# A change to a kernel

A Trainium2 kernel in raw Bass. Each change is traced through the code before it is run; then its result is given, and at the end why.

## The inputs

From the reference program:

~~~python
kernel_name = 'mk_xattn_ffn_d2_seqx_r8_1f18a5'
~~~

The reference program's inputs, by name, type and shape:

~~~text
x: float32 [8, 128, 128]
ctx_768: float32 [8, 128, 96]
L0_xattn_Wq: float32 [128, 128]
L0_xattn_bq: float32 [128]
L0_xattn_Wkv: float32 [256, 96]
L0_xattn_bkv: float32 [256]
L0_xattn_Wo: float32 [128, 128]
L0_xattn_bo: float32 [128]
L0_ffn_router_w: float32 [8, 128]
L0_ffn_expert_fc: float32 [8, 128, 512]
L0_ffn_expert_proj: float32 [8, 128, 512]
L1_xattn_Wq: float32 [128, 128]
L1_xattn_bq: float32 [128]
L1_xattn_Wk: float32 [96, 128]
L1_xattn_bk: float32 [128]
L1_xattn_Wv: float32 [96, 128]
L1_xattn_bv: float32 [128]
L1_xattn_Wo: float32 [128, 128]
L1_xattn_bo: float32 [128]
L1_ffn_Wg: float32 [128, 8]
L1_ffn_bg: float32 [8]
L1_ffn_W1: float32 [8, 128, 256]
L1_ffn_b1: float32 [8, 256]
L1_ffn_W2: float32 [8, 256, 128]
L1_ffn_b2: float32 [8, 128]
~~~

## The kernel

This version passes the check below. Parts that the changes do not touch are left out, as marked.

~~~python
import concourse.bass as bass
from concourse import mybir
from contextlib import ExitStack
import math
B, L, D = 8, 128, 128
M, DC = 128, 96
H, DH = 16, 8
E = 8
F0, F1 = 4 * D, 2 * D
N = B * L
P = 128
C0, C1 = F0 // P, F1 // P
HB = B // 2
HT = (N // 2 + E * (P - 1)) // P
TILES = 2 * HT
XS_PARTS = [(0, 2), (2, 6), (6, HT)]
SCALE = float(DH) ** -0.5
CLAMP = 10000.0 / SCALE
TEMP = 5.0
LAG = 4
YR = 4
VLAG = LAG + 1
STEPS = 2 * B + LAG + 3
PTR = 8
TRR = 4
FLOOR = 2.0 ** -96
FLOOR_SHIFT = -CLAMP + 96 * math.log(2.0) / SCALE
GATE_EPS = 1e-9
LN_EPS = 1e-5
A_COLS = dict(wk=512, wv=128, bk=4, bv=1, bq=4, wq=512)
R_COLS = dict(wo0=128, bo0=128, rw=8, wk=512, wv=128, wq=512, bq=4, bk=4, bv=1, wo1=128, bo1=128,
              wg=8, bg=8)
A_FIRST = 512 + 128 + 4 + 1
def columns(sizes):
    at, out = 0, {}
    for name, n in sizes.items():
        out[name] = (at, at + n)
        at += n
    return out, at
A_AT, A_N = columns(A_COLS)
R_AT, R_N = columns(R_COLS)
def build(nc, x_in, ctx_in, wa_in, wr_in, fc_in, proj_in, w1_in, w2_in, b2_in, out):
    fp32, bf16, i32 = mybir.dt.float32, mybir.dt.bfloat16, mybir.dt.int32
    ALU, ACT, AX = mybir.AluOpType, mybir.ActivationFunctionType, mybir.AxisListType.X
    AXY = mybir.AxisListType.XY
    slots_x = [nc.dram_tensor(f"slots_x{h}", (HT * P, D), fp32, kind="Internal").ap() for h in range(2)]
    slots_y = [nc.dram_tensor(f"slots_y{h}", (HT * P, D), fp32, kind="Internal").ap() for h in range(2)]
    ctx = ExitStack()
    with ctx:
        def sb(name, shape, dt=fp32):
            return ctx.enter_context(nc.sbuf_tensor(name, shape, dt))
        def sem(name):
            return ctx.enter_context(nc.semaphore(name))
# ... lines 54 to 56 left out
        before = sb("before", [P, P], bf16)
# ... lines 58 to 72 left out
        def wcol(layer, name):
            if layer == 0 and name in A_AT:
                lo, hi = A_AT[name]
                return wa[:, lo:hi]
            lo, hi = R_AT[name + str(layer) if name in ("wo", "bo") else name]
            return wr[:, lo:hi]
        xr = sb("xr", [P, B, D])
        xn = sb("xn", [P, B, D])
        xT = sb("xT", [P, N])
        q4 = sb("q4", [P, 4, N])
        k4 = sb("k4", [P, 4, N])
        vaug = sb("vaug", [P, B, H, 32])
        work = sb("work", [P, 4096])
        work2 = sb("work2", [P, 2048])
        mx = sb("mx", [P, B, H])
        mT = sb("mT", [H, TRR, L])
        PT = sb("PT", [P, PTR, 512])
# ... lines 90 to 92 left out
        OT = sb("OT", [P, B, L])
# ... lines 94 to 130 left out
        gsum = sb("gsum", [P, B])
        gates = sb("gates", [P, B, E])
        gT = sb("gT", [E, B, L])
        hT = work2[:].rearrange("p (h c n) -> p h c n", h=2, c=C1)
        ps = ctx.enter_context(nc.psum_tensor("ps", [P, 8, 512], fp32))
        s_x, s_ctx, s_wa, s_wq, s_wr = sem("s_x"), sem("s_ctx"), sem("s_wa"), sem("s_wq"), sem("s_wr")
        s_fc, s_b2, s_zero = sem("s_fc"), sem("s_b2"), sem("s_zero")
        s_w12 = [sem(f"s_w12_{e}") for e in range(E)]
        scattered = [sem(f"scattered{h}") for h in range(2)]
        pool_const = sem("pool_const")
        dve_const = sem("dve_const")
        dve_chain, act_chain, pool_chain = sem("dve_chain"), sem("act_chain"), sem("pool_chain")
        ln_var, ln_rstd, ln_norm, ln_tr, ln_xT = (sem(n) for n in ("ln_var", "ln_rstd", "ln_norm", "ln_tr", "ln_xT"))
        bo_added = sem("bo_added")
        k_ps, k_sb, v_ps, v_sb, q_ps, q_sb = (sem(n) for n in ("k_ps", "k_sb", "v_ps", "v_sb", "q_ps", "q_sb"))
        guard_in, guard_cnt, guard_tot, nan_known, ot_guarded = (
            sem(n) for n in ("guard_in", "guard_cnt", "guard_tot", "nan_known", "ot_guarded"))
        s_ps, s_top, top_clip, m_ps, m_sb = (sem(n) for n in ("s_ps", "s_top", "top_clip", "m_ps", "m_sb"))
        t_row = [sem(f"t_row{i}") for i in range(TRR)]
        st_ps, p_clamp = sem("st_ps"), sem("p_clamp")
        o_ps, o_sb, t_ps, att_sb, a_ps, ot_sb, y_ps = (
            sem(n) for n in ("o_ps", "o_sb", "t_ps", "att_sb", "a_ps", "ot_sb", "y_ps"))
        lg_ps, oh_rdy, cum_ps, slot_rdy, eid_rdy = (
            sem(n) for n in ("lg_ps", "oh_rdy", "cum_ps", "slot_rdy", "eid_rdy"))
        xsT_ps, xsT_sb, fc_rdy, h_ps, h_relu, h_sq, yt_ps, yt_sb = (
            sem(n) for n in ("xsT_ps", "xsT_sb", "fc_rdy", "h_ps", "h_relu", "h_sq", "yt_ps", "yt_sb"))
        lg1_ps, lg1_sub, lg1_exp, gates_rdy, gT_ps, gT_sb, b2_ps, b2_added = (
            sem(n) for n in ("lg1_ps", "lg1_sub", "lg1_exp", "gates_rdy", "gT_ps", "gT_sb", "b2_ps", "b2_added"))
        up_ps, hT_rdy, dn_ps, x_exp = (sem(n) for n in ("up_ps", "hT_rdy", "dn_ps", "x_exp"))
        s_out = sem("s_out")
        xs_in = [[sem(f"xs_in{h}_{i}") for i in range(len(XS_PARTS))] for h in range(2)]
        b_done = sem("b_done")
        y_out = [sem(f"y_out{i}") for i in range(YR)]
        moe_added = sem("moe_added")
        gathered = [sem(f"gathered{b}") for b in range(B)]
        CONSTS = 6
        SB = lambda l, j: 4 * B * l + j + 1
        BB = lambda l, b: l * B + b + 1
        y_bank = lambda layer, half: (2, 1 if layer == 0 else 7)[half]
        o_step = lambda b: VLAG + 2 * b + (3 if VLAG % 2 and 2 * b + 8 <= 2 * B else 2)
        Q_STEP = {4: (4,), 5: (5,), 6: (6, 7)}
        QS = lambda layer, i: 4 * layer + i
        FLIP = 2 * (1 - LAG % 2)
        K_BANK = [[0, 1, 2, 3, 4, 5, 6, 3], [0, 2, 1, 2, 3, 4, 5, 6]]
        Q_BANK = [[5, 6, 7, 3], [2, 6, 7, 0]]
        V_BANK = [[5, 6], [3, 4]]
        LN_BANK = [[4, 4], [1, 2], [0, None], [0, 6]]
        LG_BANK = (1, 7)
        GT_BANK = (6, 7)
        UP_BANK = ((3, 4), (5, 0))
        DN_BANK = (1, 2)
        ROUTE = 0
        H_BANK, XT_BANK, Y_BANK = (3, 4), 5, 1
        RING = [{}, {}]
        for layer in range(2):
            for n in range(STEPS):
                m = n - LAG
                if layer == 1 and n == 8:
                    for i in range(4, 8):
                        RING[1]["q", i] = len(RING[1])
                if 0 <= m < 2 * B:
                    RING[layer]["st", 2 * m] = len(RING[layer])
                if 0 <= m < 2 * B:
                    RING[layer]["st", 2 * m + 1] = len(RING[layer])
                if layer == 0:
                    for i in Q_STEP.get(n, ()):
                        RING[0]["q", i] = len(RING[0])
                if layer == 1 and n == 7:
                    RING[1]["ln"] = len(RING[1])
                if layer == 1 and n == 10:
                    RING[1]["guard"] = len(RING[1])
        ring_at = lambda layer, what: 3 + RING[layer][what] % 3
        ring_no = lambda layer, what: len(RING[0]) * layer + RING[layer][what] + 1
        XT_NO = lambda k, half: 2 * k + half + 1 - (k == 3)
        block = ctx.enter_context(nc.Block())
        @block.sync
        def _(sp):
            sp.dma_start(ctxT[:], ctx_in).then_inc(s_ctx, 16)
            sp.dma_start(wa[:, 0:A_FIRST], wa_in[:, 0:A_FIRST]).then_inc(s_wa, 16)
            sp.dma_start(wa[:, A_FIRST:A_N], wa_in[:, A_FIRST:A_N]).then_inc(s_wq, 16)
            sp.dma_start(wr[:], wr_in).then_inc(s_wr, 16)
            sp.dma_start(proj[:], proj_in).then_inc(s_fc, 16)
            sp.dma_start(b2[:], b2_in).then_inc(s_b2, 16)
            sp.wait_ge(pool_const, CONSTS)
            for h in range(2):
                sp.dma_start(slots_x[h].rearrange("(t p) d -> p t d", p=P),
                             zeros[:].unsqueeze(1).to_broadcast([P, HT, D])).then_inc(s_zero, 16)
            sp.dma_start(fc[:], fc_in).then_inc(s_fc, 16)
            def shift_rows(layer):
                for b in range(B):
                    sp.wait_ge(m_sb, BB(layer, b))
                    sp.dma_start(q4[DH:P:32, :, L * b:L * b + L], mT[:, b % TRR, :]).then_inc(t_row[b % TRR], 16)
                    if layer == 1 and b >= 1:
                        expert_weights(b - 1)
            def expert_weights(e):
                sp.dma_start(w1[:, e, :], w1_in[:, e, :]).then_inc(s_w12[e], 16)
                sp.dma_start(w2[:, e], w2_in[:, e]).then_inc(s_w12[e], 16)
# ... lines 228 to 247 left out
            def link(ins):
                count[0] += 1
                ins.then_inc(pool_chain, 1)
                pool.wait_ge(pool_chain, count[0])
# ... lines 252 to 266 left out
            def rsqrt(k, half):
                pool.wait_ge(ln_var, 2 * k + half + 1)
                sl = slice(4 * half, 4 * half + 4)
                nc.gpsimd.tensor_tensor(rstd[:, sl], ve[:, sl], minus_half[:, sl], ALU.pow).then_inc(ln_rstd, 1)
            def add_bo(layer, half):
                pool.wait_ge(s_wr, 16)
                pool.wait_ge(ln_norm, 4 * layer + half + 1)
                sl = slice(4 * half, 4 * half + 4)
                nc.gpsimd.tensor_tensor(xr[:, sl, :], xr[:, sl, :],
                                        wcol(layer, "bo").unsqueeze(1).to_broadcast([P, 4, D]),
                                        ALU.add).then_inc(bo_added, 1)
# ... lines 278 to 282 left out
            def scatter(h):
                pool.wait_ge(slot_rdy, h + 1)
                pool.wait_ge(ln_norm, 3 + h)
                for b in range(HB * h, HB * h + HB):
                    pool.indirect_dma_start(slots_x[h], bass.IndirectOffsetOnAxis(slot_i[:, b:b + 1], 0),
                                            xn[:, b, :], None).then_inc(scattered[h], 16)
            def gather(h):
                for i in range(YR):
                    pool.wait_ge(y_out[i], 16 * ((HT * (h + 1) + YR - 1 - i) // YR))
                for b in range(HB * h, HB * h + HB):
                    pool.indirect_dma_start(yg[:, b, :], None, slots_y[h],
                                            bass.IndirectOffsetOnAxis(slot_i[:, b:b + 1], 0)).then_inc(gathered[b], 16)
# ... lines 295 to 321 left out
        def _(act):
            act.dma_start(xr[:], x_in.rearrange("(b t) d -> t b d", t=L)).then_inc(s_x, 16)
            count = [0]
            def link(ins):
                count[0] += 1
                ins.then_inc(act_chain, 1)
                act.wait_ge(act_chain, count[0])
            def ln_evac(k, half):
                act.wait_ge(ln_tr, 2 * k + half + 1)
                if k == 1 and half == 0:
                    act.wait_ge(q_ps, 8)
                if k == 2:
                    act.wait_ge(lg_ps, half + 1)
                if k == 3 and half == 0:
                    act.wait_ge(q_ps, 16)
                nc.scalar.activation(xT[:, 512 * half:512 * half + 512], ps[:, LN_BANK[k][half], :],
                                     ACT.Copy).then_inc(ln_xT, 1)
            def ln_evac_ring():
                act.wait_ge(ln_tr, 6)
                act.wait_ge(lg_ps, 2)
                nc.scalar.activation(xT[:, 512:1024], ps[:, ring_at(1, "ln"), :], ACT.Copy).then_inc(b_done, 1)
            def keys_evac(layer, i):
                act.wait_ge(k_ps, 8 * layer + i + 1)
                half, k = divmod(i, 4)
                nc.scalar.activation(k4[:, k, 512 * half:512 * half + 512], ps[:, K_BANK[layer][i], :], ACT.Identity,
                                     bias=bk4[:, layer, k:k + 1],
                                     accum_out=qk_sums[:, i:i + 1] if layer else None).then_inc(k_sb, 1)
            def values_evac(half):
                act.wait_ge(v_ps, 2 + half + 1)
                src = ps[:, V_BANK[1][half], :].rearrange("p (q g x) -> p q g x", g=4, x=16)
                dst = vaug[:].rearrange("p b (c j g) x -> p (b c) j g x", c=2, j=2)
                for j in range(2):
                    ins = nc.scalar.activation(dst[:, 8 * half:8 * half + 8, j, :, 8 * j:8 * j + 8],
                                               src[:, :, :, 8 * j:8 * j + 8], ACT.Copy)
                ins.then_inc(v_sb, 1)
            def queries_evac(layer, i):
                act.wait_ge(q_ps, 8 * layer + i + 1)
                half, k = divmod(i, 4)
                nc.scalar.activation(q4[:, k, 512 * half:512 * half + 512], ps[:, Q_BANK[layer][i], :], ACT.Identity,
                                     bias=wcol(layer, "bq")[:, k:k + 1],
                                     accum_out=qk_sums[:, 8 + i:9 + i] if layer else None).then_inc(q_sb, 1)
            def queries_evac_ring(layer, i):
                act.wait_ge(q_ps, 8 * layer + i + 1)
                nc.scalar.activation(q4[:, i % 4, 512:1024], ps[:, ring_at(layer, ("q", i)), :], ACT.Identity,
                                     bias=wcol(layer, "bq")[:, i % 4:i % 4 + 1],
                                     accum_out=qk_sums[:, 8 + i:9 + i] if layer else None).then_inc(b_done, 1)
            def guard_evac():
                act.wait_ge(guard_tot, 1)
                nc.scalar.activation(gsb[:], ps[:, ring_at(1, "guard"), 0:B + 1], ACT.Copy).then_inc(b_done, 1)
            def attention(layer):
                def exp(j):
                    act.wait_ge(st_ps, SB(layer, j))
                    if SB(layer, j) > PTR:
                        act.wait_ge(o_ps, SB(layer, j) - PTR)
                    nc.scalar.activation(PT[:, j % PTR, :], ps[:, ring_at(layer, ("st", j)), :], ACT.Exp,
                                         scale=SCALE).then_inc(b_done, 1)
                def top_evac(b):
                    act.wait_ge(m_ps, BB(layer, b))
                    if BB(layer, b) > TRR:
                        act.wait_ge(t_row[b % TRR], 16 * ((BB(layer, b) - 1) // TRR))
                    nc.scalar.activation(mT[:, b % TRR, :], ps[0:H, 7, 384:512], ACT.Copy).then_inc(m_sb, 1)
                def o_evac(b):
                    act.wait_ge(o_ps, SB(layer, 4 * b + 3))
                    if layer * B + b >= 2:
                        act.wait_ge(t_ps, layer * B + b - 1)
                    nc.scalar.activation(osb[:, b % 2, :], ps[:, 6, 0:256], ACT.Copy).then_inc(o_sb, 1)
                for n in range(STEPS):
                    m = n - LAG
                    if layer == 1 and n == 8:
                        for i in range(4, 8):
                            queries_evac_ring(1, i)
                    if 0 <= m < 2 * B:
                        exp(2 * m)
                    if n % 2 == 0 and 2 <= n <= 2 * B:
                        top_evac(n // 2 - 1)
                    if 0 <= m < 2 * B:
                        exp(2 * m + 1)
                    if layer == 0 and n < 2:
                        keys_evac(0, 4 + 2 * n)
                        keys_evac(0, 5 + 2 * n)
                    if layer == 0 and n == 2:
                        ln_evac(0, 1)
                    if layer == 0:
                        for i in Q_STEP.get(n, ()):
                            queries_evac_ring(0, i)
                    if layer == 1 and n == 7:
                        ln_evac_ring()
                    if layer == 1 and n == 10:
                        guard_evac()
                    b, last = divmod(n - VLAG, 2)
                    if last and 0 <= b < B:
                        o_evac(b)
                    if layer == 0 and n == 17:
                        ln_evac(1, 0)
                    if layer == 0 and n == 16:
                        keys_evac(1, 0)
                    if layer == 0 and 18 <= n <= 20:
                        keys_evac(1, n - 17)
                    if layer == 1 and n < 2:
                        keys_evac(1, 4 + 2 * n)
                        keys_evac(1, 5 + 2 * n)
                    if layer == 1 and n in (2, 3):
                        values_evac(n - 2)
                    if layer == 1 and n == 19:
                        ln_evac(3, 0)
                    if layer == 1 and n == 21:
                        gate_exp(0)
            def gate_exp(half):
                act.wait_ge(lg1_sub, half + 1)
                sl = slice(4 * half, 4 * half + 4)
                nc.scalar.activation(pr[:, sl, :], lg[:, sl, :], ACT.Exp, scale=1.0 / TEMP).then_inc(lg1_exp, 1)
            act.wait_ge(s_wa, 16)
            act.wait_ge(dve_const, 1)
            for i in range(4):
                keys_evac(0, i)
            ln_evac(0, 0)
            for i in range(4):
                queries_evac(0, i)
            attention(0)
            def fc_copy(t):
                expert = act.value_load(eid[0:1, t:t + 1], min_val=0, max_val=E - 1)
                if t >= 2:
                    act.wait_ge(h_ps, t - 1)
                nc.scalar.activation(fcb[:, t % 2, :], fc[:, bass.ds(expert, 1), :].rearrange("p a f -> p (a f)"),
                                     ACT.Copy).then_inc(fc_rdy, 1)
            ln_evac(1, 1)
            act.wait_ge(eid_rdy, 1)
            act.wait_ge(s_fc, 32)
            fc_copy(0)
            fc_copy(1)
            for t in range(TILES):
                act.wait_ge(h_ps, t + 1)
                if t >= 2:
                    act.wait_ge(h_sq, t - 1)
                nc.scalar.activation(hr[:, t % 2, :], ps[:, H_BANK[t % 2], :], ACT.Relu).then_inc(h_relu, 1)
                if t + 2 == HT:
                    act.wait_ge(eid_rdy, 2)
                if t + 2 < TILES:
                    fc_copy(t + 2)
                if t == 20:
                    ln_evac(2, 0)
                if t == 21:
                    queries_evac(1, 0)
                    queries_evac(1, 1)
            queries_evac(1, 2)
            queries_evac(1, 3)
            attention(1)
            def gates_evac(half):
                act.wait_ge(gT_ps, half + 1)
                nc.scalar.activation(gT[:, 4 * half:4 * half + 4, :].rearrange("p b l -> p (b l)"),
                                     ps[0:E, GT_BANK[half], :], ACT.Copy).then_inc(gT_sb, 1)
            for idx in range(2 * E):
                e = idx % E
                act.wait_ge(s_w12[e], 32)
                for c in range(C1):
                    act.wait_ge(up_ps, C1 * idx + c + 1)
                    if idx >= 2:
                        act.wait_ge(dn_ps, idx - 1)
                    nc.scalar.activation(hT[:, idx % 2, c, :], ps[:, UP_BANK[idx % 2][c], :], ACT.Gelu,
                                         bias=w1[:, e, F1 + c:F1 + c + 1]).then_inc(hT_rdy, 1)
                if idx == 3:
                    ln_evac(3, 1)
                if idx == 5:
                    gate_exp(1)
                if idx == 6:
                    gates_evac(0)
                if idx == 11:
                    gates_evac(1)
        @block.vector
        def _(dve):
            count = [0]
            def link(ins):
                count[0] += 1
                ins.then_inc(dve_chain, 1)
                dve.wait_ge(dve_chain, count[0])
            def ln_stats(k, half):
                bs = range(4 * half, 4 * half + 4)
                sl = slice(4 * half, 4 * half + 4)
                for b in bs:
                    ins = nc.vector.bn_stats(stats[:, b, :], xr[:, b, :])
                link(ins)
                for b in bs:
                    ins = nc.vector.bn_aggr(mv[:, b, :], stats[:, b, :])
                link(ins)
                nc.vector.tensor_scalar(ve[:, sl], mv[:, sl, 1], LN_EPS, None, ALU.add).then_inc(ln_var, 1)
            def ln_normalise(k, half):
                dve.wait_ge(ln_rstd, 2 * k + half + 1)
                if k == 2:
                    dve.wait_ge(scattered[half], 16 * HB)
                if k in (1, 3):
                    dve.wait_ge(ln_tr, 2 * k - 1 + half)
                for b in range(4 * half, 4 * half + 4):
                    ins = nc.vector.tensor_scalar(xn[:, b, :], xr[:, b, :], mv[:, b, 0:1], rstd[:, b:b + 1],
                                                  ALU.subtract, ALU.mult)
                ins.then_inc(ln_norm, 1)
            def v_evac(half):
                dve.wait_ge(v_ps, half + 1)
                src = ps[:, V_BANK[0][half], :].rearrange("p (q g x) -> p q g x", g=4, x=16)
                dst = vaug[:].rearrange("p b (c j g) x -> p (b c) j g x", c=2, j=2)
                for j in range(2):
                    ins = nc.vector.tensor_copy(dst[:, 8 * half:8 * half + 8, j, :, 8 * j:8 * j + 8],
                                                src[:, :, :, 8 * j:8 * j + 8])
                ins.then_inc(v_sb, 1)
            def attention(layer):
                def tops(j):
                    dve.wait_ge(s_ps, SB(layer, j))
                    b, g = divmod(j, 4)
                    nc.vector.tensor_reduce(mx[:, b, 4 * g:4 * g + 4], ps[:, j % 3, :].rearrange("p (k m) -> p k m", m=M),
                                            axis=AX, op=ALU.max).then_inc(s_top, 1)
                def clip_tops(b):
                    dve.wait_ge(s_top, SB(layer, 4 * b + 3))
                    link(nc.vector.tensor_scalar(mx[:, b, :], mx[:, b, :], -CLAMP, CLAMP, ALU.max, ALU.min))
                    nc.vector.tensor_scalar(mx[:, b, :], mx[:, b, :], FLOOR_SHIFT, None, ALU.max).then_inc(top_clip, 1)
                def norm(b):
                    dve.wait_ge(t_ps, BB(layer, b))
                    t = ps[:, 7, 0:256].rearrange("p (q x) -> p q x", x=32)
                    link(nc.vector.reciprocal(rc[:, b % 2, :].rearrange("p (q j) -> p q j", j=2), t[:, :, 16:18]))
                    if layer * B + b >= 2:
                        dve.wait_ge(a_ps, layer * B + b - 1)
                    nc.vector.tensor_tensor(
                        att[:, b % 2, :].rearrange("p (q j d) -> p q j d", j=2, d=DH),
                        t[:, :, 0:16].rearrange("p q (j d) -> p q j d", d=DH),
                        rc[:, b % 2, :].rearrange("p (q j) -> p q j", j=2).unsqueeze(3).to_broadcast([P, 8, 2, DH]),
                        ALU.mult).then_inc(att_sb, 1)
                def ot(b):
                    dve.wait_ge(a_ps, BB(layer, b))
                    ins = nc.vector.tensor_scalar(OT[:, b, :], ps[:, 7, 256:384], wcol(layer, "bv"), None, ALU.add)
                    ins.then_inc(ot_sb, 1)
                def guarded(half):
                    dve.wait_ge(ot_sb, BB(1, 4 * half + 3))
                    sl = slice(4 * half, 4 * half + 4)
                    nc.vector.copy_predicated(OT[:, sl, :], nan_any[:, 0:1].unsqueeze(2).to_broadcast([P, 4, L]),
                                              vmean[:, sl].unsqueeze(2).to_broadcast([P, 4, L])).then_inc(ot_guarded, 1)
                def add_and_stats(half):
                    dve.wait_ge(y_ps, 2 * layer + half + 1)
                    dve.wait_ge(bo_added, 2 * layer + half + 1)
                    sl = slice(4 * half, 4 * half + 4)
                    link(nc.vector.tensor_tensor(xr[:, sl, :], ps[:, y_bank(layer, half), :].rearrange("p (b d) -> p b d", b=4),
                                                 xr[:, sl, :], ALU.add))
                    ln_stats(2 * layer + 1, half)
                for n in range(STEPS):
                    if n < 2 * B:
                        tops(2 * n)
                        tops(2 * n + 1)
                    if layer == 0 and n in (2, 3):
                        v_evac(n - 2)
                    if layer == 1 and n == 4:
                        moe_add()
                        ln_stats(2, 1)
                    if layer == 1 and n == 6:
                        ln_normalise(2, 1)
                    if layer == 1 and n == 9:
# ... lines 574 to 607 left out
            def guard_count():
                dve.wait_ge(b_done, ring_no(1, ("q", 7)))
                link(nc.vector.tensor_tensor(tn2[:], qk_sums[:], qk_sums[:], ALU.not_equal))
                nc.vector.tensor_reduce(nan_rows[:], tn2[:], axis=AX, op=ALU.add).then_inc(guard_cnt, 1)
            def guard_means():
                dve.wait_ge(b_done, ring_no(1, "guard"))
                nc.vector.tensor_scalar(vmean[:], gsb[:, 0:B], 1.0 / M, wcol(1, "bv"), ALU.mult, ALU.add).then_inc(nan_known, 1)
                nc.vector.tensor_scalar(nan_any[:], gsb[:, B:B + 1], 0.5, None, ALU.is_gt).then_inc(nan_known, 1)
                dve.wait_ge(nan_known, 2)
            def moe_add():
                for b in range(HB, B):
                    dve.wait_ge(gathered[b], 16)
                    ins = nc.vector.tensor_tensor(xr[:, b, :], xr[:, b, :], yg[:, b, :], ALU.add)
                link(ins)
            def first_max(src, top, onehot, bs=slice(0, B)):
                n = bs.stop - bs.start
                link(nc.vector.tensor_reduce(top[:, bs], src[:, bs, :], axis=AX, op=ALU.max))
                link(nc.vector.tensor_tensor(eq[:, bs, :], src[:, bs, :], top[:, bs].unsqueeze(2).to_broadcast([P, n, E]), ALU.is_equal))
                link(nc.vector.tensor_tensor(eq[:, bs, :], eq[:, bs, :], rank_down[:].unsqueeze(1).to_broadcast([P, n, E]), ALU.mult))
                link(nc.vector.tensor_reduce(lgm[:, bs], eq[:, bs, :], axis=AX, op=ALU.max))
                return nc.vector.tensor_tensor(onehot[:, bs, :], eq[:, bs, :], lgm[:, bs].unsqueeze(2).to_broadcast([P, n, E]), ALU.is_equal)
            def gate_logits(half):
                sl = slice(4 * half, 4 * half + 4)
                dve.wait_ge(lg1_ps, half + 1)
                link(nc.vector.tensor_tensor(lg[:, sl, :], ps[:, LG_BANK[half], 0:32].rearrange("p (b e) -> p b e", e=E),
                                             wcol(1, "bg").unsqueeze(1).to_broadcast([P, 4, E]), ALU.add))
                link(nc.vector.tensor_reduce(m1[:, sl], lg[:, sl, :], axis=AX, op=ALU.max))
                nc.vector.tensor_tensor(lg[:, sl, :], lg[:, sl, :], m1[:, sl].unsqueeze(2).to_broadcast([P, 4, E]),
                                        ALU.subtract).then_inc(lg1_sub, 1)
            def gate_probs(half):
                sl = slice(4 * half, 4 * half + 4)
                dve.wait_ge(lg1_exp, half + 1)
                link(nc.vector.tensor_reduce(gsum[:, sl], pr[:, sl, :], axis=AX, op=ALU.add))
                link(nc.vector.reciprocal(gsum[:, sl], gsum[:, sl]))
                link(nc.vector.tensor_tensor(pr[:, sl, :], pr[:, sl, :], gsum[:, sl].unsqueeze(2).to_broadcast([P, 4, E]), ALU.mult))
            def gate_tops(half):
                sl = slice(4 * half, 4 * half + 4)
                link(first_max(pr, m1, oh2, sl))
                link(nc.vector.scalar_tensor_tensor(p2[:, sl, :], oh2[:, sl, :], -2.0, pr[:, sl, :], ALU.mult, ALU.add))
                link(first_max(p2, m2, gates, sl))
            def gate_values(half):
                sl = slice(4 * half, 4 * half + 4)
                link(nc.vector.tensor_tensor(gates[:, sl, :], gates[:, sl, :], oh2[:, sl, :], ALU.add))
                link(nc.vector.tensor_tensor(gates[:, sl, :], gates[:, sl, :], pr[:, sl, :], ALU.mult))
                link(nc.vector.tensor_tensor(gsum[:, sl], m1[:, sl], m2[:, sl], ALU.add))
                link(nc.vector.tensor_scalar(gsum[:, sl], gsum[:, sl], GATE_EPS, None, ALU.add))
                link(nc.vector.reciprocal(gsum[:, sl], gsum[:, sl]))
                nc.vector.tensor_tensor(gates[:, sl, :], gates[:, sl, :], gsum[:, sl].unsqueeze(2).to_broadcast([P, 4, E]),
                                        ALU.mult).then_inc(gates_rdy, 1)
            def choose(h):
                bs = slice(HB * h, HB * h + HB)
                dve.wait_ge(lg_ps, h + 1)
                link(nc.vector.tensor_copy(lg[:, bs, :], ps[:, ROUTE, 0:E * HB].rearrange("p (b e) -> p b e", e=E)))
                first_max(lg, m1, oh, bs).then_inc(oh_rdy, 1)
            def place_tiles_of_experts(h):
                dve.wait_ge(cum_ps, h + 1)
                link(nc.vector.tensor_scalar(tiles_i[:, h, :], ps[:, ROUTE, 96:104], float(P - 1), None, ALU.add))
                link(nc.vector.tensor_scalar(tiles_i[:, h, :], tiles_i[:, h, :], 7, None, ALU.logical_shift_right))
                link(nc.vector.tensor_copy(tiles_f[:, h, :], tiles_i[:, h, :]))
                link(nc.vector.tensor_tensor(upsel[:, h], upto[:], tiles_f[:, h, :].unsqueeze(1).to_broadcast([P, E, E]), ALU.mult))
            def place_bases(h):
                link(nc.vector.tensor_reduce(ends[:, h, :], upsel[:, h], axis=AX, op=ALU.add))
                link(nc.vector.tensor_tensor(base[:, h, :], ends[:, h, :], tiles_f[:, h, :], ALU.subtract))
                link(nc.vector.tensor_scalar(base[:, h, :], base[:, h, :], float(P), None, ALU.mult))
            def place_slots(h):
                bs = slice(HB * h, HB * h + HB)
                link(nc.vector.tensor_tensor(oh2[:, bs, :], ps[:, ROUTE, 64:96].rearrange("p (b e) -> p b e", e=E),
                                             base[:, h, :].unsqueeze(1).to_broadcast([P, HB, E]), ALU.add))
                link(nc.vector.tensor_tensor(oh2[:, bs, :], oh2[:, bs, :], oh[:, bs, :], ALU.mult))
                link(nc.vector.tensor_reduce(slot_f[:, bs], oh2[:, bs, :], axis=AX, op=ALU.add))
                nc.vector.tensor_copy(slot_i[:, bs], slot_f[:, bs]).then_inc(slot_rdy, 1)
            def place_experts(h):
                link(nc.vector.tensor_tensor(cmp[:, h], ends[:, h, :].unsqueeze(1).to_broadcast([P, HT, E]),
                                             tile_no[:].unsqueeze(2).to_broadcast([P, HT, E]), ALU.is_le))
                ts = slice(HT * h, HT * h + HT)
                link(nc.vector.tensor_reduce(eid_f[:, ts], cmp[:, h], axis=AX, op=ALU.add))
                nc.vector.tensor_scalar(eid[:, ts], eid_f[:, ts], float(E - 1), None, ALU.min).then_inc(eid_rdy, 1)
            def place(h):
                place_tiles_of_experts(h)
                place_bases(h)
                place_slots(h)
# ... lines 689 to 709 left out
            def xsT_evac(t):
                dve.wait_ge(xsT_ps, t + 1)
                if t >= 2:
                    dve.wait_ge(h_ps, t - 1)
                nc.vector.tensor_copy(xsT[:, t % 2, :], ps[:, XT_BANK, 0:P]).then_inc(xsT_sb, 1)
            def y_evac(t):
                dve.wait_ge(yt_ps, t + 1)
                if t >= YR:
                    dve.wait_ge(y_out[t % YR], 16 * (t // YR))
                nc.vector.tensor_copy(ys[:, t % YR, :], ps[:, Y_BANK, 0:D]).then_inc(yt_sb, 1)
# ... lines 720 to 770 left out
        def _(pe):
            mm = nc.tensor.matmul
            def k_proj(layer, i):
                half, k = divmod(i, 4)
                mm(ps[:, K_BANK[layer][i], :], wcol(layer, "wk")[0:DC, P * k:P * k + P],
                   ctxT[:, 512 * half:512 * half + 512], start=True, stop=True).then_inc(k_ps, 1)
            def v_proj(layer, half):
                for i in range(4):
                    b = 4 * half + i
                    ins = mm(ps[:, V_BANK[layer][half], 128 * i:128 * i + 128], ctxT[:, M * b:M * b + M],
                             wcol(layer, "wv")[0:DC, :], start=True, stop=True)
                ins.then_inc(v_ps, 1)
            def ln_transpose(k, half):
                pe.wait_ge(ln_norm, 2 * k + half + 1)
                for i in range(4):
                    ins = nc.tensor.transpose(ps[:, LN_BANK[k][half], 128 * i:128 * i + 128], xn[:, 4 * half + i, :], ident[:])
                ins.then_inc(ln_tr, 1)
            def q_proj(layer, i):
                half, k = divmod(i, 4)
                if k == 0:
                    pe.wait_ge(ln_xT, 4 * layer + half + 1)
                mm(ps[:, Q_BANK[layer][i], :], wcol(layer, "wq")[:, P * k:P * k + P], xT[:, 512 * half:512 * half + 512],
                   start=True, stop=True).then_inc(q_ps, 1)
            def second_half(layer, n):
                if layer == 0 and n == 0:
                    pe.wait_ge(ln_xT, 1)
                    k_proj(0, 4)
                    pe.wait_ge(q_sb, 1)
                    k_proj(0, 5)
                if layer == 0 and n == 1:
                    pe.wait_ge(q_sb, 2)
                    k_proj(0, 6)
                    pe.wait_ge(q_sb, 4)
                    k_proj(0, 7)
                if layer == 0 and n == 2:
                    pe.wait_ge(k_sb, 5)
                    ln_transpose(0, 1)
                    pe.wait_ge(k_sb, 6)
                    v_proj(0, 0)
                if layer == 0 and n == 3:
                    pe.wait_ge(k_sb, 7)
                    v_proj(0, 1)
                if layer == 0:
                    for i in Q_STEP.get(n, ()):
                        query(0, i)
                if layer == 1 and n == 0:
                    k_proj(1, 4)
                    k_proj(1, 5)
                if layer == 1 and n == 1:
                    k_proj(1, 6)
                    pe.wait_ge(q_sb, QS(1, 2))
                    k_proj(1, 7)
                if layer == 1 and n == 2:
                    pe.wait_ge(k_sb, 13)
                    v_proj(1, 0)
                if layer == 1 and n == 3:
                    pe.wait_ge(k_sb, 14)
                    v_proj(1, 1)
                if layer == 1 and n == 7:
                    pe.wait_ge(b_done, ring_no(1, "ln") - 3)
                    pe.wait_ge(ln_norm, 6)
                    for i in range(4):
                        ins = nc.tensor.transpose(ps[:, ring_at(1, "ln"), 128 * i:128 * i + 128], xn[:, 4 + i, :], ident[:])
                    ins.then_inc(ln_tr, 1)
            def query(layer, i):
                pe.wait_ge(b_done, ring_no(layer, ("q", i)) - 3)
                mm(ps[:, ring_at(layer, ("q", i)), :], wcol(layer, "wq")[:, P * (i - 4):P * (i - 4) + P], xT[:, 512:1024],
                   start=True, stop=True).then_inc(q_ps, 1)
            def second_queries():
                pe.wait_ge(b_done, ring_no(1, "ln"))
                for i in range(4, 8):
                    query(1, i)
            def attention(layer):
                def scores(n):
                    b, u = divmod(n, 2)
                    if u == 0 and b % 4 == 0:
                        pe.wait_ge(k_sb, 8 * layer + b + 4)
                        if b == 4:
                            pe.wait_ge(b_done, ring_no(layer, ("q", 7)))
                        else:
                            pe.wait_ge(q_sb, QS(layer, 4))
                    if n >= 1:
                        pe.wait_ge(s_top, SB(layer, 2 * n - 2))
                def scores_t(m):
                    b, u = divmod(m, 2)
                    if m == 0 and layer == 0:
                        pe.wait_ge(k_sb, 8)
                        pe.wait_ge(ln_xT, 2)
                        pe.wait_ge(v_sb, 1)
                    if m == 0 and layer == 1:
                        pe.wait_ge(v_sb, 4)
                    if u == 0:
                        pe.wait_ge(t_row[b % TRR], 16 * ((BB(layer, b) - 1) // TRR + 1))
                    if ring_no(layer, ("st", 2 * m + 1)) > 3:
                        pe.wait_ge(b_done, ring_no(layer, ("st", 2 * m + 1)) - 3)
                def score(n, i, k):
                    b, u = divmod(n, 2)
                    r = 32 * (2 * u + i)
                    ins = mm(ps[:, (2 * n + i) % 3, P * k:P * k + P], q4[r:r + 32, k, L * b:L * b + L],
                             k4[r:r + 32, k, M * b:M * b + M], start=True, stop=True, tile_position=(r, 0))
                    if k == 3:
                        ins.then_inc(s_ps, 1)
                def score_t(m, i, k):
                    b, u = divmod(m, 2)
                    r = 32 * ((2 * u + i) ^ FLIP)
                    ins = mm(ps[:, ring_at(layer, ("st", 2 * m + i)), P * k:P * k + P], k4[r:r + 32, k, M * b:M * b + M],
                             q4[r:r + 32, k, L * b:L * b + L], start=True, stop=True, tile_position=(r, 0))
                    if k == 3:
                        ins.then_inc(st_ps, 1)
                def top_transpose(b):
                    if layer == 0:
                        pe.wait_ge(s_top, SB(layer, 4 * b + 3))
                    else:
                        pe.wait_ge(top_clip, b + 1)
                    at = b - 4
                    if b == 0:
                        pe.wait_ge(q_sb, QS(layer, 3))
                    if at >= 0:
                        pe.wait_ge(ot_sb, BB(layer, at))
                    elif b > 0:
                        pe.wait_ge(m_sb, BB(layer, b - 1))
                    nc.tensor.transpose(ps[0:H, 7, 384:512], mx[:, b, :], ident[:]).then_inc(m_ps, 1)
                def values(j):
                    b, at = divmod(j, 4)
                    g = at ^ FLIP
                    c, first = g // 2, g % 2 == 0
                    if layer == 0:
                        pe.wait_ge(b_done, ring_no(0, ("st", j)))
                    else:
                        pe.wait_ge(p_clamp, j + 1)
                    if at == 0:
                        if b % 4 == 0:
                            pe.wait_ge(v_sb, 2 * layer + 2)
                        if b > 0:
                            pe.wait_ge(o_sb, BB(layer, b - 1))
                    for k in range(4):
                        ins = mm(ps[32 * k:32 * k + 32, 6, 128 * c:128 * c + 128], vaug[:, b, 4 * g + k, :],
                                 PT[:, j % PTR, 128 * k:128 * k + 128], start=first, stop=not first,
                                 tile_position=(0, 32 * k))
                    ins.then_inc(o_ps, 1)
                def o_transpose(b):
                    pe.wait_ge(o_sb, BB(layer, b))
                    pe.wait_ge(m_sb, BB(layer, min(b + 3, B - 1)))
                    if b > 0:
                        pe.wait_ge(ot_sb, BB(layer, b - 1))
                    for c in range(2):
                        ins = nc.tensor.transpose(ps[:, 7, 128 * c:128 * c + 128], osb[:, b % 2, 128 * c:128 * c + 128], ident[:])
                    ins.then_inc(t_ps, 1)
                def a_transpose(b):
                    pe.wait_ge(att_sb, BB(layer, b))
                    nc.tensor.transpose(ps[:, 7, 256:384], att[:, b % 2, :], ident[:]).then_inc(a_ps, 1)
                def out_proj(half):
                    pe.wait_ge(s_wr, 16)
                    pe.wait_ge(s_top, SB(layer, 4 * B - 3 + half))
                    if layer == 0 and half == 1:
                        pe.wait_ge(k_sb, 11)
                    if layer == 0:
                        pe.wait_ge(ot_sb, BB(0, 4 * half + 3))
                    else:
                        pe.wait_ge(ot_guarded, half + 1)
                    for i in range(4):
                        ins = mm(ps[:, y_bank(layer, half), 128 * i:128 * i + 128], OT[:, 4 * half + i, :], wcol(layer, "wo"),
                                 start=True, stop=True)
                    ins.then_inc(y_ps, 1)
                for n in range(STEPS):
# ... lines 936 to 949 left out
                    if layer == 1 and n == 10:
                        pe.wait_ge(b_done, ring_no(1, "guard") - 3)
                        pe.wait_ge(guard_in, 1)
                        pe.wait_ge(guard_cnt, 1)
                        mm(ps[:, ring_at(1, "guard"), 0:B], wcol(1, "wv")[0:DC, :], ctxsum[:], start=True, stop=True)
                        mm(ps[:, ring_at(1, "guard"), B:B + 1], ones[:], nan_rows[:], start=True, stop=True).then_inc(guard_tot, 1)
                    for b in range(B):
                        if n == o_step(b) + 1:
# ... lines 958 to 969 left out
                    if layer == 0 and n == 16:
                        pe.wait_ge(s_top, SB(0, 4 * B - 1))
                        k_proj(1, 0)
                    if layer == 0 and n == 17:
                        ln_transpose(1, 0)
                        k_proj(1, 1)
                    if layer == 0 and n == 18:
                        router(0)
                        k_proj(1, 2)
                    if layer == 0 and n == 19:
                        pe.wait_ge(k_sb, 10)
                        k_proj(1, 3)
                        ranks(0)
                    if layer == 1 and n == 18:
                        pe.wait_ge(s_top, SB(1, 4 * B - 2))
                        ln_transpose(3, 0)
                    if layer == 1 and n == 20:
                        pe.wait_ge(s_top, SB(1, 4 * B - 1))
                        gate_scores(0)
                    if layer == 1 and n == 21:
# ... lines 990 to 993 left out
            def gate_scores(half):
                pe.wait_ge(ln_xT, XT_NO(3, half))
                for i in range(4):
                    b = 4 * half + i
                    ins = mm(ps[:, LG_BANK[half], E * i:E * i + E], xT[:, L * b:L * b + L], wcol(1, "wg"), start=True, stop=True)
                ins.then_inc(lg1_ps, 1)
            def expert_up(idx):
                half, e = divmod(idx, E)
                if idx == 0:
                    pe.wait_ge(b_done, ring_no(1, ("st", 4 * B - 1)))
                if idx < E:
                    pe.wait_ge(s_w12[e], 32)
                if idx >= 2:
                    pe.wait_ge(hT_rdy, C1 * (idx - 1))
                for c in range(C1):
                    mm(ps[:, UP_BANK[idx % 2][c], :], w1[:, e, P * c:P * c + P], xT[:, 512 * half:512 * half + 512],
                       start=True, stop=True).then_inc(up_ps, 1)
            def expert_down(idx):
# ... lines 1012 to 1017 left out
                for i in range(4):
                    for c in range(C1):
                        ins = mm(ps[:, DN_BANK[idx % 2], P * i:P * i + P], hT[:, idx % 2, c, P * i:P * i + P], w2[:, e, c, :],
                                 start=(c == 0), stop=(c == C1 - 1))
                ins.then_inc(dn_ps, 1)
            def gates_transpose(half):
                pe.wait_ge(gates_rdy, half + 1)
                for i in range(4):
                    ins = nc.tensor.transpose(ps[0:E, GT_BANK[half], L * i:L * i + L], gates[:, 4 * half + i, :], ident[:])
                ins.then_inc(gT_ps, 1)
            def gated_b2(half):
                pe.wait_ge(gT_sb, half + 1)
                pe.wait_ge(s_b2, 16)
                for i in range(4):
                    ins = mm(ps[:, GT_BANK[half], D * i:D * i + D], gT[:, 4 * half + i, :], b2[:], start=True, stop=True)
                ins.then_inc(b2_ps, 1)
            def router(h):
                pe.wait_ge(ln_xT, 3 + h)
                if h == 0:
                    pe.wait_ge(k_sb, 9)
                if h == 1:
                    pe.wait_ge(eid_rdy, 1)
                for i in range(HB):
                    b = HB * h + i
                    ins = mm(ps[:, ROUTE, E * i:E * i + E], xT[:, L * b:L * b + L], wcol(0, "rw"), start=True, stop=True)
                ins.then_inc(lg_ps, 1)
            def ranks(h):
                pe.wait_ge(oh_rdy, h + 1)
                mine = oh[:, HB * h:HB * h + HB, :]
                mm(ps[:, ROUTE, 64:96], before[:], mine.rearrange("p b e -> p (b e)"), start=True, stop=False)
                for b in range(HB - 1):
                    mm(ps[:, ROUTE, 64 + E * (b + 1):96].rearrange("p (b e) -> p b e", e=E), ones_bf[:],
                       mine[:, b:b + 1, :].to_broadcast([P, HB - 1 - b, E]), start=False, stop=(b == HB - 2))
                for b in range(HB):
                    ins = mm(ps[:, ROUTE, 96:104], ones_bf[:], mine[:, b, :], start=(b == 0), stop=(b == HB - 1))
                ins.then_inc(cum_ps, 1)
            pe.wait_ge(s_ctx, 16)
            pe.wait_ge(s_wa, 16)
            for i in range(4):
                k_proj(0, i)
            pe.wait_ge(pool_const, CONSTS)
            ln_transpose(0, 0)
            pe.wait_ge(s_wq, 16)
            for i in range(3):
                q_proj(0, i)
            pe.wait_ge(k_sb, 4)
            q_proj(0, 3)
            attention(0)
            pe.wait_ge(k_sb, 12)
            ln_transpose(1, 1)
            router(1)
            def xs_transpose(t):
                for i, (lo, _) in enumerate(XS_PARTS):
                    if t % HT == lo:
                        pe.wait_ge(xs_in[t // HT][i], 16)
                if t >= 1:
                    pe.wait_ge(xsT_sb, t)
                nc.tensor.transpose(ps[:, XT_BANK, 0:P], xs[:, t, :], ident[:]).then_inc(xsT_ps, 1)
            def up(t):
                pe.wait_ge(xsT_sb, t + 1)
                pe.wait_ge(fc_rdy, t + 1)
                if t >= 2:
                    pe.wait_ge(h_relu, t - 1)
                for c in range(C0):
                    ins = mm(ps[:, H_BANK[t % 2], P * c:P * c + P], fcb[:, t % 2, P * c:P * c + P], xsT[:, t % 2, :],
                             start=True, stop=True)
                ins.then_inc(h_ps, 1)
            def down(t):
                expert = pe.value_load(eid[0:1, t:t + 1], min_val=0, max_val=E - 1)
                pe.wait_ge(h_sq, t + 1)
                if t >= 1:
                    pe.wait_ge(yt_sb, t)
                for c in range(C0):
                    ins = mm(ps[:, Y_BANK, 0:D], h2[:, t % 2, P * c:P * c + P],
                             proj[:, bass.ds(expert, 1), c, :].rearrange("p a d -> p (a d)"),
                             start=(c == 0), stop=(c == C0 - 1))
                ins.then_inc(yt_ps, 1)
            xs_transpose(0)
            pe.wait_ge(eid_rdy, 1)
            for t in range(TILES):
                if t + 1 < TILES:
                    xs_transpose(t + 1)
                if t == 0:
                    ranks(1)
                up(t)
                if t == HT:
                    pe.wait_ge(eid_rdy, 2)
                if t >= 1:
                    down(t - 1)
                if t == 20:
                    ln_transpose(2, 0)
                if t == 21:
                    q_proj(1, 0)
                    q_proj(1, 1)
            q_proj(1, 2)
# ... lines 1113 to 1132 left out
_OUT = (8, 128, 128)
def kernel(**inputs):
# ... lines 1135 to 1137 left out
    def get(name):
        return np.asarray(inputs[name])
    def rows(a):
        out = np.zeros((P, a.shape[1]), a.dtype)
        out[:a.shape[0]] = a
        return out
    def spaced(a):
        out = np.zeros((a.shape[0], 4, 4, 32), a.dtype)
        out[..., 0:DH] = a.reshape(a.shape[0], 4, 4, DH)
        return out.reshape(a.shape[0], 512)
    def bias4(a):
        out = np.zeros((4, 32, 4), a.dtype)
        out[:, 0:DH, :] = a.reshape(4, 4, DH).transpose(1, 2, 0)
        return out.reshape(P, 4)
    def spread(a):
        return np.broadcast_to(a[None, :], (P, a.shape[0]))
# ... lines 1154 to 1178 left out
    for name, a in arrays.items():
        in_map["in_" + name] = np.ascontiguousarray(a)
        args.append(nc.dram_tensor("in_" + name, in_map["in_" + name].shape, mybir.dt.from_np(in_map["in_" + name].dtype), kind="ExternalInput").ap())
    out = nc.dram_tensor("out", (N, D), mybir.dt.float32, kind="ExternalOutput").ap()
# ... lines 1183 to 1186 left out
~~~

## The check

Each version is built for the chip and then run in the instruction-level simulator with its race detector on. The run must end, and the outputs must be finite and agree with the reference within bounds. A version can fail by a data race, a semaphore race, a deadlock, NaN or inf, wrong values, a read of memory that it has not written, or a refusal by the build. The simulator fills memory that was never written with NaN and refuses most reads of bytes that still belong to an earlier tile. The race detector takes semaphore waits and drains, with what follows from them, as order. Queue order serves between TensorE's matmuls and transposes, except in the row-tile case below; on another engine it does not order a compute instruction's write after an earlier compute instruction's read, whatever the distance. It also counts as data races, when nothing orders them, two engines on one PSUM bank and 32-partition quadrant, reads included; two matmuls from different row tiles of one tiling mode into one bank and quadrant; and two Pool instructions in which different Q7 cores both read or both write the same 16 partitions, the cores being counted from each operand's start partition. A wait on an engine's compute instruction covers its earlier compute instructions. Most reads of SBUF or PSUM bytes last written under another tensor's name are refused, padding included.

## Change 1, to the kernel above

~~~diff
--- before.py
+++ after.py
@@ -172,8 +172,9 @@
         QS = lambda layer, i: 4 * layer + i
         FLIP = 2 * (1 - LAG % 2)
         K_BANK = [[0, 1, 2, 3, 4, 5, 6, 3], [0, 2, 1, 2, 3, 4, 5, 6]]
+        S_BANK = lambda layer, j: j if layer == 1 and j < 6 else j % 3
         Q_BANK = [[5, 6, 7, 3], [2, 6, 7, 0]]
-        V_BANK = [[5, 6], [3, 4]]
+        V_BANK = [[5, 6], [7, 6]]
         LN_BANK = [[4, 4], [1, 2], [0, None], [0, 6]]
         LG_BANK = (1, 7)
         GT_BANK = (6, 7)
@@ -417,11 +418,6 @@
                         keys_evac(1, 0)
                     if layer == 0 and 18 <= n <= 20:
                         keys_evac(1, n - 17)
-                    if layer == 1 and n < 2:
-                        keys_evac(1, 4 + 2 * n)
-                        keys_evac(1, 5 + 2 * n)
-                    if layer == 1 and n in (2, 3):
-                        values_evac(n - 2)
                     if layer == 1 and n == 19:
                         ln_evac(3, 0)
                     if layer == 1 and n == 21:
@@ -444,11 +440,17 @@
                     act.wait_ge(h_ps, t - 1)
                 nc.scalar.activation(fcb[:, t % 2, :], fc[:, bass.ds(expert, 1), :].rearrange("p a f -> p (a f)"),
                                      ACT.Copy).then_inc(fc_rdy, 1)
-            ln_evac(1, 1)
+            keys_evac(1, 4)
+            keys_evac(1, 5)
+            keys_evac(1, 6)
+            keys_evac(1, 7)
             act.wait_ge(eid_rdy, 1)
             act.wait_ge(s_fc, 32)
             fc_copy(0)
+            ln_evac(1, 1)
             fc_copy(1)
+            values_evac(0)
+            values_evac(1)
             for t in range(TILES):
                 act.wait_ge(h_ps, t + 1)
                 if t >= 2:
@@ -526,7 +528,7 @@
                 def tops(j):
                     dve.wait_ge(s_ps, SB(layer, j))
                     b, g = divmod(j, 4)
-                    nc.vector.tensor_reduce(mx[:, b, 4 * g:4 * g + 4], ps[:, j % 3, :].rearrange("p (k m) -> p k m", m=M),
+                    nc.vector.tensor_reduce(mx[:, b, 4 * g:4 * g + 4], ps[:, S_BANK(layer, j), :].rearrange("p (k m) -> p k m", m=M),
                                             axis=AX, op=ALU.max).then_inc(s_top, 1)
                 def clip_tops(b):
                     dve.wait_ge(s_top, SB(layer, 4 * b + 3))
@@ -813,19 +815,6 @@
                 if layer == 0:
                     for i in Q_STEP.get(n, ()):
                         query(0, i)
-                if layer == 1 and n == 0:
-                    k_proj(1, 4)
-                    k_proj(1, 5)
-                if layer == 1 and n == 1:
-                    k_proj(1, 6)
-                    pe.wait_ge(q_sb, QS(1, 2))
-                    k_proj(1, 7)
-                if layer == 1 and n == 2:
-                    pe.wait_ge(k_sb, 13)
-                    v_proj(1, 0)
-                if layer == 1 and n == 3:
-                    pe.wait_ge(k_sb, 14)
-                    v_proj(1, 1)
                 if layer == 1 and n == 7:
                     pe.wait_ge(b_done, ring_no(1, "ln") - 3)
                     pe.wait_ge(ln_norm, 6)
@@ -849,7 +838,11 @@
                             pe.wait_ge(b_done, ring_no(layer, ("q", 7)))
                         else:
                             pe.wait_ge(q_sb, QS(layer, 4))
-                    if n >= 1:
+                    if layer == 1 and n in (1, 2):
+                        pass
+                    elif layer == 1 and n in (3, 4, 5):
+                        pe.wait_ge(s_top, SB(layer, 2 * n - 5))
+                    elif n >= 1:
                         pe.wait_ge(s_top, SB(layer, 2 * n - 2))
                 def scores_t(m):
                     b, u = divmod(m, 2)
@@ -857,8 +850,6 @@
                         pe.wait_ge(k_sb, 8)
                         pe.wait_ge(ln_xT, 2)
                         pe.wait_ge(v_sb, 1)
-                    if m == 0 and layer == 1:
-                        pe.wait_ge(v_sb, 4)
                     if u == 0:
                         pe.wait_ge(t_row[b % TRR], 16 * ((BB(layer, b) - 1) // TRR + 1))
                     if ring_no(layer, ("st", 2 * m + 1)) > 3:
@@ -866,7 +857,7 @@
                 def score(n, i, k):
                     b, u = divmod(n, 2)
                     r = 32 * (2 * u + i)
-                    ins = mm(ps[:, (2 * n + i) % 3, P * k:P * k + P], q4[r:r + 32, k, L * b:L * b + L],
+                    ins = mm(ps[:, S_BANK(layer, 2 * n + i), P * k:P * k + P], q4[r:r + 32, k, L * b:L * b + L],
                              k4[r:r + 32, k, M * b:M * b + M], start=True, stop=True, tile_position=(r, 0))
                     if k == 3:
                         ins.then_inc(s_ps, 1)
@@ -1063,8 +1054,13 @@
             pe.wait_ge(k_sb, 4)
             q_proj(0, 3)
             attention(0)
+            for i in range(4, 8):
+                k_proj(1, i)
             pe.wait_ge(k_sb, 12)
             ln_transpose(1, 1)
+            v_proj(1, 0)
+            pe.wait_ge(k_sb, 16)
+            v_proj(1, 1)
             router(1)
             def xs_transpose(t):
                 for i, (lo, _) in enumerate(XS_PARTS):
~~~

### Trace

**Step 1. The hunks.**
- `S_BANK` is new: layer 1, j < 6 takes bank j (0..5); all else takes j % 3. `V_BANK[1]` goes from banks 3, 4 to 7, 6.
- ACT attention loses `keys_evac(1, 4..7)` and `values_evac(0..1)`.
- ACT after `attention(0)` gains those six; `ln_evac(1, 1)` moves behind `fc_copy(0)`.
- DVE `tops` and PE `score` use `S_BANK`.
- PE `second_half` loses `k_proj(1, 4..7)`, `v_proj(1, *)`, and waits q_sb 6, k_sb 13, k_sb 14.
- PE `scores` alters s_top waits for layer 1, n = 1..5.
- `scores_t` loses `v_sb >= 4`.
- PE after `attention(0)` gains the projections and `wait_ge(k_sb, 16)`.

**Step 2. Moved key projections.** K_BANK[1][4..7] = 3, 4, 5, 6. Are the layer 0 readers finished? Banks 3..5 are read by layer 0 exps; `values(j)` waits `b_done` for `("st", j)`, and j = 31 is the last ring entry, number 36. Bank 6 is read by `o_evac(7)`; `o_transpose(7)` waits `o_sb` 8. Overwriting `k4` half 1 on ACT follows `k_ps` 13..16, behind all layer 0 score matmuls on PE. Closed by those waits.

**Step 3. Moved value projections.** `v_proj(1, 0)` writes bank 7. `top_evac` reads it on ACT, `norm` and `ot` on DVE. The preceding `ln_transpose(1, 1)` waits `ln_norm` 4, which follows `add_and_stats(1)`, `y_ps` 2 and so `ot_sb` 8; `m_sb` 8 was awaited by `o_transpose`. `v_proj(1, 1)` writes bank 6 after `k_sb` 16, so `keys_evac(1, 7)` has read it. The `vaug` rewrite waits `v_ps` 3 and 4, after every layer 0 `values` matmul. No conflict.

**Step 4. Later users of banks 3..7.** `xs_transpose(0)` writes 5 and `up(0)` writes 3: both follow `k_sb` 16. `q_proj(1, 1)` writes 6 and `q_proj(1, 2)` writes 7, where the values lay. `q_proj(1, 0)` waits `ln_xT` 5, incremented by `ln_evac(2, 0)`, which is behind `values_evac(1)` on ACT. That wait covers both evacuations. The removed `v_sb >= 4` protected old banks 3 and 4; `values` keeps its own `v_sb` 4.

**Step 5. Can the new order on ACT deadlock?** `ln_evac(1, 1)` now stands behind `eid_rdy` 1. `router(1)` needs `ln_xT` 4, and itself waits `eid_rdy` 1, so the first eid cannot depend on `router(1)` in the working order. It comes from `ranks(0)` at n = 19 inside `attention(0)`. `k_ps` 13..16 and `v_ps` 3, 4 come from PE before `router(1)`. PE's `k_sb` 16 needs only the four evacuations at the head of ACT's section. No cycle.

**Step 6. First trips of `scores` in layer 1.** SB(1, j) = 33 + j.
- n = 0: j = 0, 1, banks 0, 1, after `q_sb` 8 and `k_sb` 12.
- n = 1, 2: j = 2..5, banks 2..5, no s_top wait. Banks 3 and 4 were last read by ACT Relu, ahead of the awaited `queries_evac(1, 3)`; bank 5 by `xsT_evac`, awaited in `up(21)`. First use is ordered.
- n = 3: j = 6, 7, banks 0, 1; the wait is SB(1, 1), so tops 0 and 1 are done. Sufficient.

**Step 7. n = 4.** The wait is SB(1, 3): only tops 0..3 are guaranteed. j = 8 takes bank 2, last read by tops(2): fine. j = 9 takes 9 % 3 = 0, written by j = 6 at n = 3, so tops(6) must have read. The wait falls three short. The formula 2n - 5 suits a ring of six, but the bank formula has returned to three. Could another wait cover it? `scores_t(0)` waits `t_row[0]` 48, reaching through `m_sb` 9 and `top_clip` 1 to tops(3); more only if DVE's clip is placed later. `top_transpose(1)` waits `top_clip` 2, hence tops(7). Its place relative to `score(4, 1, k)` is in left-out lines; if it stands between i = 0 and i = 1, it orders this write.

**Step 8. The ring at n = 4.** RING[1] starts with st 0 at bank 3 and st 1 at bank 4. `score_t(0, 0)` overwrites bank 3, read by tops(3): covered by SB(1, 3). `score_t(0, 1)` overwrites bank 4, read by tops(4), which SB(1, 3) does not cover. The `b_done` wait is 36 + 2 - 3 = 35, about ACT exps only. Same dependence on the hidden position of `top_transpose(1)`, or of `clip_tops(0)` on DVE.

**Step 9. n = 5.** The wait is SB(1, 5). st 2 goes to bank 5, read by tops(5): covered. j = 10 takes bank 1, read by tops(7): covered if `top_transpose(1)` was issued at n = 4. j = 11 takes 11 % 3 = 2, written by j = 8 at n = 4 and read by tops(8). `top_transpose(1)` in its own data needs only tops 4..7. `scores_t(1)` has u = 1, so no t_row, and `b_done` 37, which is exp 0. Nothing printed orders tops(8) before this write; a `clip_tops(1)` queued behind tops(8) could. At n = 6 the old wait, tops(10), returns.

**Step 10. What an unordered pair means.** DVE reads the bank with `tensor_reduce` while PE may write the same bank and quadrants. The Trainium skill's PSUM page says the hardware neither arbitrates nor stalls such a pair and raises `PSUM_COLLISION`. The detector needs only the missing order, whatever the timing.

**Step 11. Weighing.** The relocated projections close. The shortened s_top waits do not match a bank rotation of three: tops(6) and tops(4) at n = 4, tops(8) at n = 5. The body of the step loop and DVE's clip placement are left out and would have to cover all three accidentally. The forecast is a data race on PSUM between `score` or `score_t` and `tops`, in layer 1 around n = 4 or 5. A pass would rest on `top_clip` covering these reads.

Verdict before the run: it fails with a data race (chance of passing: 20 in 100).

### Result

The version failed with a data race.

~~~text
PsumBankConflict: PSUM bank conflict (core 0): PE WRITE(ps) and the earlier DVE READ(ps) both use PSUM bank 0, partitions 0-31, and nothing orders them: the earlier instruction is DVE instruction #249 and engine PE is only synchronized with DVE instructions through #246.
Prior Instruction I-1790 : DVE TensorReduce wait:S[s_ps]>=39 out=[dt.float32@mx_set+24:[[128, 128], [1, 4]]] in=[dt.float32@ps_set:[[4096, 128], [128, 4], [1, 128]]] op=AluOpType.max axis=AxisListType.X  update:S[s_top]++1
Current Instruction I-4005 :  PE Matmult out=[dt.float32@ps_set:[[4096, 128], [1, 128]]] in=[dt.float32@k4_set+131328:[[4096, 32], [1, 128]], dt.float32@q4_set+131328:[[4096, 32], [1, 128]]] start_tensor_calc=True stop_tensor_calc=True tile_size=(32, 128) tile_position=(32, 0) 
~~~

## Trying a fix

Steps 7 to 9 found it: DVE #249, waiting `s_ps` 39, is `tops(6)`; the bank 0 PE write is j = 9, covered only through #246. The n = 4 and 5 waits must match rotation three, as `2 * n - 2` does; `2 * n - 5` fits n = 3 alone.

~~~diff
--- before.py
+++ after.py
@@ -841,5 +841,5 @@
                     if layer == 1 and n in (1, 2):
                         pass
-                    elif layer == 1 and n in (3, 4, 5):
+                    elif layer == 1 and n == 3:
                         pe.wait_ge(s_top, SB(layer, 2 * n - 5))
                     elif n >= 1:
~~~

At n = 4 the wait becomes SB(1, 6), covering tops(6) for j = 9 and tops(3), tops(4) for the ring. At n = 5 it becomes SB(1, 8), covering tops(8) and tops(5). Both counts come from scores of earlier steps, so no cycle arises. The six-bank start and moved projections stay. The remaining risk is a fault in the left-out step loop hidden by the first stop; a pass is likely. Chance of passing: 87 in 100.

The patched version passed the check.

The run confirms that the patched waits order the reported pair and leave no other finding in this check; the patched version was not run on a chip. The patch cures the fault. It keeps the six-bank start, the moved projections and the lower count awaited at n = 3, and takes back only the lowered counts at n = 4 and 5. The wait at n = 5 was not tested apart from the one at n = 4.

## Why change 1 failed

The deciding rule, that two engines on one PSUM bank and quadrant need an order, comes from the check and the message. Before the change, `2 * n - 2` gave it at every n from 1 on. The Trainium skill's PSUM page gives the chip side: an overlap is not arbitrated, raises `PSUM_COLLISION` and mostly gives the reader wrong data. A chip would be harmed whenever the two overlap.

The trace in hindsight. The forecast was right. Step 7 decided it, with the wait "three short" of the reader. Steps 7 to 9 left open whether `top_transpose(1)` or clip placement in left-out lines supplies the order; the message settles it for the write by j = 9. Step 8's pair (bank 4, `tops(4)`) and step 9's (bank 1, `tops(7)`, and bank 2, `tops(8)`) are not named by the message and were not run by themselves; the patched version covers them with SB(1, 6) and SB(1, 8).

To carry over. When a buffer rotation is widened for only the first few trips, recompute for each trip around the return to the short rotation which earlier reader used that bank, and check that the wait's value, or another wait, covers it.
